# A change to a kernel

A Trainium2 kernel in Tile for eight cores. Each change is traced through the code before it is run; then its result is given, and at the end why.

## The inputs

From the reference program:

~~~python
kernel_name = 'mk_macaron_d1_jaxref_r4_ecf8da'
~~~

The reference program's inputs, by name, type and shape, before any split over the cores:

~~~text
L0_attn_x: bfloat16 [2, 1024, 512]
L0_attn_w_q: bfloat16 [512, 512]
L0_attn_w_k: bfloat16 [512, 512]
L0_attn_w_v: bfloat16 [512, 512]
L0_attn_w_o: bfloat16 [512, 512]
L0_ffn_weight: bfloat16 [512, 512]
L0_ffn_bias: bfloat16 [512]
L0_ffn_ln_gamma: bfloat16 [512]
L0_ffn_ln_beta: bfloat16 [512]
~~~

## The kernel

This version passes the check below.

~~~python
import numpy as np
import ml_dtypes
import concourse.bass as bass
from concourse.bass_isa import ReduceOp as RO
import concourse.tile as tile
from concourse import mybir
from concourse.libnrt import ArmIdentity
from concourse.kernels.custom_comms.operand import get_peer_info
BF = mybir.dt.bfloat16
F32 = mybir.dt.float32
I16 = mybir.dt.int16
I32 = mybir.dt.int32
AF = mybir.ActivationFunctionType
AL = mybir.AluOpType
AX = mybir.AxisListType
ET = mybir.EngineType
SHIFT = 35.0
L_LO = 1e-25
L_HI = 1e33
LN_EPS = 1e-5
EPS_LL = 1e-10 / (1.0 + 1e-5)
HALF_LL = 0.5 * (1.0 + 1e-5) ** -0.5
SLOT = (0, 2, 1, 3)
SCALE = float(1.0 / np.sqrt(32.0))
def input_shard_spec():
    heads = (("core_b", "hbm"), None)
    return {
        "L0_attn_x": ("core_a", None, None),
        "L0_attn_w_q": heads,
        "L0_attn_w_k": heads,
        "L0_attn_w_v": heads,
    }
def _constants():
    ident = np.eye(128, dtype=np.float32)
    rot = np.zeros((128, 128), np.float32)
    for p in range(128):
        if p % 32 < 16:
            rot[p + 16, p] = -1.0
        else:
            rot[p - 16, p] = 1.0
    t = np.arange(1024, dtype=np.float32)
    inv = (1.0 / 10000.0 ** (np.arange(0, 32, 2, dtype=np.float32) / np.float32(32))).astype(np.float32)
    fr = np.outer(t, inv)
    emb = np.concatenate([fr, fr], -1)
    cos = np.tile(np.cos(emb).T, (4, 1))
    sin = np.tile(np.sin(emb).T, (4, 1))
    bf = ml_dtypes.bfloat16
    return (
        np.concatenate([ident, rot], 1).astype(bf),
        np.concatenate([cos, sin], 1).astype(np.float32),
    )
_BY = {}
for _k in range(128):
    _a = ArmIdentity(_k, n=128)
    _BY[_a.logical] = _a
def _peer(arm, r):
    dst = _BY[arm.logical - arm.logical % 8 + r].pa
    return get_peer_info(arm.pa, dst)
def kernel(tc, ins, outs):
    nc = tc.nc
    ident_np, trig_np = _constants()
    cst_d = nc.inline_tensor(ident_np, name="cst_tab")
    trig_d = nc.inline_tensor(trig_np, name="trig_tab")
    x_d = ins["L0_attn_x"][0]
    out_d = outs[0]
    with (
        tc.sbuf_pool(name="cpool", bufs=1) as cp,
        tc.sbuf_pool(name="wpool", bufs=1) as wp,
        tc.sbuf_pool(name="stat", bufs=4) as sp,
        tc.sbuf_pool(name="work", bufs=3) as wk,
        tc.sbuf_pool(name="probs", bufs=4) as pb,
        tc.psum_pool(name="psum", bufs=2) as pp,
    ):
        gat = [cp.tile([128, 4, 4, 128], BF, name="gat0"), cp.tile([128, 2, 4, 4, 64], BF, name="gat1")]
        PW = [128, 64, 64]
        crecv = [cp.tile([128, 4, PW[p]], BF, name=f"crecv{p}") for p in range(3)]
        yrecv = [cp.tile([128, 4 if p else 8, 512], BF, name=f"yrecv{p}") for p in range(3)]
        frecv = cp.tile([1, 8, 16], F32, name="frecv")
        crecv_x = cp.tile([128, 4, 256], BF, name="crecv_x")
        yrecv_x = cp.tile([128, 8, 2, 512], BF, name="yrecv_x")
        pid = nc.sync.partition_id()
        with tc.collective(
            replica_groups=[list(range(8))],
            shared_outs=[b[:] for b in (*gat, *crecv, *yrecv, frecv, crecv_x, yrecv_x)],
            sems=14,
        ) as cc:
            g_sem, c_sem, y_sem = cc.sems[0:2], cc.sems[2:5], (cc.sems[5:7], cc.sems[7:9], cc.sems[9:11])
            f_sem, cx_sem, yx_sem, g2_sem, g3_sem = cc.sems[11], c_sem[0], y_sem[0], cc.sems[12], cc.sems[13]
            def group_send(jobs, with_flag=False):
                total, ftotal = {}, set()
                for arm in tc.SwitchCoreId([ET.Pool], n=128):
                    me = arm.logical % 8
                    g, j = me // 4 * 4, me % 4
                    order = (j ^ 2, j ^ 3, j ^ 1, j) if SLOT[j] < 2 else (j ^ 1, j, j ^ 2, j ^ 3)
                    for k, (dst_of, src_of, recvs) in enumerate(jobs):
                        for r in order:
                            info = _peer(arm, g + r)
                            sem = next(sem for sem, senders, _ in recvs if j in senders)
                            cc.remote_dma(
                                dst_of(j), src_of(r), remote_sem=sem,
                                pid=info.peer_pid, routing_id=info.peer_routing_id,
                                dma_engine_mask=info.peer_dma_mask,
                            )
                        for q, (_, senders, _) in enumerate(recvs):
                            inc = sum(
                                bin(_peer(_BY[arm.logical - me + g + x], me).peer_dma_mask).count("1") for x in senders
                            )
                            total.setdefault((k, q), set()).add(inc)
                    if with_flag:
                        finc = 0
                        for r in range(8):
                            info = _peer(arm, r)
                            cc.remote_dma(
                                frecv[:, me, :], flag[:], remote_sem=f_sem, pid=info.peer_pid,
                                routing_id=info.peer_routing_id, dma_engine_mask=info.peer_dma_mask,
                            )
                            finc += bin(_peer(_BY[arm.logical - me + r], me).peer_dma_mask).count("1")
                        ftotal.add(finc)
                for k, (_, _, recvs) in enumerate(jobs):
                    for q, (sem, _, bufs) in enumerate(recvs):
                        assert len(total[k, q]) == 1, total
                        cc.wait_inc(sem, total[k, q].pop(), acquire=bufs, expected_ns=2200)
                if with_flag:
                    assert len(ftotal) == 1, ftotal
                    cc.wait_inc(f_sem, ftotal.pop(), acquire=[frecv[:]], expected_ns=2200)
            region = tc.manual_schedule(engines={ET.PE, ET.Activation, ET.DVE, ET.Pool})
            region.__enter__()
            wf = wp.tile([128, 4, 512], BF, name="wf")
            wv_ = ins["L0_ffn_weight"].rearrange("(o p) f -> p o f", p=128)
            cst = cp.tile([128, 256], BF, name="cst")
            nc.scalar.dma_start(out=wf[:, 0:2, :], in_=wv_[:, 0:2, :])
            nc.scalar.dma_start(out=wf[:, 2:4, :], in_=wv_[:, 2:4, :])
            nc.scalar.dma_start(out=cst[:], in_=cst_d[:, :])
            nc.scalar.preload_act_table_set("natural_log_exp_and_others")
            xs = cp.tile([128, 2, 512], BF, name="xs")
            j = pid % 4
            nc.sync.dma_start(out=xs[:, 0, :], in_=x_d[bass.ds((j % 2) * 256 + (j // 2) * 128, 128), :])
            nc.sync.dma_start(out=xs[0:64, 1, :], in_=x_d[bass.ds(j * 64 + 512, 64), :])
            nc.sync.dma_start(out=xs[64:128, 1, :], in_=x_d[bass.ds(j * 64 + 768, 64), :])
            gb = cp.tile([8, 128], BF, name="gb")
            nc.sync.dma_start(out=gb[0:4, :], in_=ins["L0_ffn_ln_gamma"].rearrange("(a p) -> a p", p=128))
            nc.sync.dma_start(out=gb[4:8, :], in_=ins["L0_ffn_ln_beta"].rearrange("(a p) -> a p", p=128))
            brow0 = cp.tile([1, 512], BF, name="brow0")
            nc.sync.dma_start(out=brow0[:], in_=ins["L0_ffn_bias"].rearrange("(a p) -> a p", a=1))
            wqkv = wp.tile([128, 3, 512], BF, name="wqkv")
            for i, n in enumerate(("L0_attn_w_k", "L0_attn_w_q", "L0_attn_w_v")):
                nc.sync.dma_start(out=wqkv[:, i, :], in_=ins[n][:, :])
            trig = cp.tile([128, 2, 1024], F32, name="trig")
            tv = trig_d[:, :].rearrange("p (a t) -> p a t", a=2)
            wo = wp.tile([128, 4, 512], BF, name="wo")
            nc.sync.dma_start(out=trig[:, :, 0:512], in_=tv[:, :, 0:512])
            nc.sync.dma_start(out=wo[:], in_=ins["L0_attn_w_o"].rearrange("(o p) f -> p o f", p=128))
            nc.sync.dma_start(out=trig[:, :, 512:1024], in_=tv[:, :, 512:1024])
            ident = cst[:, 0:128]
            rot = cst[:, 128:256]
            ones_f = cp.tile([128, 128], F32, name="ones_f")
            nc.vector.memset(ones_f[:], 1.0)
            ones_b = cp.tile([128, 128], BF, name="ones_b")
            nc.vector.memset(ones_b[:], 1.0)
            warm = cp.tile([128, 512], BF, name="warm_rhs")
            nc.vector.memset(warm[:], 0.0)
            eps_ll = cp.tile([128, 1], F32, name="eps_ll")
            nc.vector.memset(eps_ll[:], EPS_LL)
            eps_ln = cp.tile([128, 1], F32, name="eps_ln")
            nc.vector.memset(eps_ln[:], LN_EPS)
            nshift = cp.tile([128, 1], F32, name="nshift")
            nc.vector.memset(nshift[:], -SHIFT)
            mrow = cp.tile([128, 2, 128], BF, name="mrow")
            nc.gpsimd.memset(mrow[:], 0.0)
            nc.gpsimd.memset(mrow[:, 0, 64:128], 1.0)
            nc.gpsimd.memset(mrow[:, 1, 0:64], -1.0e30)
            vaug = cp.tile([128, 8, 4, 33], BF, name="vaug")
            nc.gpsimd.memset(vaug[:, :, :, 32:33], 1.0)
            def moments(src):
                n = src.shape[0]
                st = sp.tile([n, 6], F32, name="st", tag=f"st{n}")
                mv = sp.tile([n, 2], F32, name="mv", tag=f"mv{n}")
                nc.vector.bn_stats(st[:], src)
                nc.vector.bn_aggr(mv[:], st[:])
                return mv
            def rstd(mv, eps):
                n = mv.shape[0]
                rs = sp.tile([n, 1], F32, name="rs", tag=f"rs{n}")
                lnv = sp.tile([n, 1], F32, name="lnv", tag=f"lnv{n}")
                nc.scalar.activation(lnv[:], mv[:, 1:2], AF.Ln, bias=eps[0:n])
                nc.scalar.activation(rs[:], lnv[:], AF.Exp, scale=-0.5)
                return rs
            def ln_stats(src, eps):
                mv = moments(src)
                return mv, rstd(mv, eps)
            def dummy(n, where=None):
                if where is None:
                    where = pp.tile([128, 512], F32, name="warm", tag="big")[:]
                for _ in range(n):
                    nc.tensor.matmul(where, ones_b[:], warm[:], start=True, stop=True)
            def normed(src, mv, rs, tag):
                n = src.shape[0]
                xn = wk.tile([n, 512], BF, name="xn", tag=f"{tag}{n}", bufs=2)
                nc.vector.tensor_scalar(
                    out=xn[:], in0=src, scalar1=mv[:, 0:1], scalar2=rs[:], op0=AL.subtract, op1=AL.mult
                )
                return xn
            def transposed(xn, tag="m"):
                n = xn.shape[0]
                ps = pp.tile([128, 4, n], BF, name="t_ps", tag=tag)
                for ft in range(4):
                    nc.tensor.transpose(ps[:, ft, :], xn[:, ft * 128 : ft * 128 + 128], ident[0:n, 0:n])
                return ps
            def parts(xn, split, tag="m"):
                n = xn.shape[0]
                out = []
                for a, b in ((0, split), (split, 4)):
                    ps = pp.tile([128, b - a, n], BF, name="t_ps", tag=tag)
                    for ft in range(a, b):
                        nc.tensor.transpose(ps[:, ft - a, :], xn[:, ft * 128 : ft * 128 + 128], ident[0:n, 0:n])
                    out.append(ps)
                return out
            def normed_parts(src, mv, rs, split, tag):
                n = src.shape[0]
                xn = wk.tile([n, 512], BF, name="xn", tag=f"{tag}{n}", bufs=2)
                for c in (slice(0, 128 * split), slice(128 * split, 512)):
                    nc.vector.tensor_scalar(
                        out=xn[:, c], in0=src[:, c], scalar1=mv[:, 0:1], scalar2=rs[:], op0=AL.subtract, op1=AL.mult
                    )
                return xn
            brow = cp.tile([1, 512], BF, name="brow")
            nc.gpsimd.tensor_scalar(out=brow[:], in0=brow0[:], scalar1=0.5, scalar2=None, op0=AL.mult)
            asum = cp.tile([128, 3], F32, name="asum")
            junk = [wk.tile([128, 1024], BF, name=f"junk{i}", tag=f"junk{i}", bufs=1) for i in range(2)]
            wt_ps = []
            def w_transposes(os_):
                for o in os_:
                    for ft in range(4):
                        nc.tensor.transpose(
                            wt_ps[ft // 2][:, ft % 2, o * 128 : o * 128 + 128],
                            wf[:, o, ft * 128 : ft * 128 + 128], ident,
                        )
            def xt_evac(xt_ps):
                xt = wk.tile([128, 4, 128], BF, name="xt", tag="xt", bufs=2)
                for ft in range(4):
                    nc.scalar.activation(
                        xt[:, ft, :], xt_ps[:, ft, :], AF.Identity, scale=gcol[:, ft : ft + 1],
                        bias=gcol[:, 4 + ft : 5 + ft],
                    )
                return xt
            def ffn1(t, xt):
                for ft in range(4):
                    nc.tensor.matmul(ys[t][:], xt[:, ft, :], wt[:, ft, :], start=False, stop=(ft == 3))
            wti = wp.tile([128, 4, 512], I16, name="wti")
            wt = wp.tile([128, 4, 512], BF, name="wt")
            wT = wp.tile([128, 3, 4, 128], BF, name="wT")
            wR = wp.tile([128, 2, 4, 128], BF, name="wR")
            x1 = cp.tile([128, 2, 512], BF, name="x1")
            xn2t = [cp.tile([128, 4, 128], BF, name="xn2t0"), cp.tile([128, 2, 4, 64], BF, name="xn2t1")]
            g_job = [
                (lambda s: gat[0][:, SLOT[s]], lambda r: xn2t[0][:],
                 [(g_sem[0], (0, 2), [gat[0][:, 0:2]]), (g2_sem, (1, 3), [gat[0][:, 2:4]])]),
                (lambda s: gat[1][:, 0, s], lambda r: xn2t[1][:, 0], [(g_sem[1], range(4), [gat[1][:, 0]])]),
                (lambda s: gat[1][:, 1, s], lambda r: xn2t[1][:, 1], [(g3_sem, range(4), [gat[1][:, 1]])]),
            ]
            def rotated(i):
                src = wT[:, i].rearrange("p f (h a k) -> p (f h) a k", a=2, k=16)
                dst = wR[:, i].rearrange("p f (h a k) -> p (f h) a k", a=2, k=16)
                nc.vector.tensor_scalar(
                    out=dst[:, :, 0, :], in0=src[:, :, 1, :], scalar1=-1.0, scalar2=None, op0=AL.mult
                )
                nc.vector.tensor_copy(dst[:, :, 1, :], src[:, :, 0, :])
            ys = [pp.tile([128, 512], F32, name="y", tag="o") for _ in range(2)]
            spare = ys[1][:]
            dummy(7, spare)
            wt_ps += [pp.tile([128, 2, 512], BF, name="wt_ps", tag="big") for _ in range(2)]
            nc.scalar.activation(
                junk[0][:], wf[:, 0:2, :].rearrange("p a f -> p (a f)"), AF.Abs, accum_out=asum[:, 0:1]
            )
            nc.scalar.activation(junk[1][:, 0:512], wf[:, 2, :], AF.Abs, accum_out=asum[:, 1:2])
            nc.vector.tensor_reduce(
                out=asum[:, 2:3], in_=wf[:, 3, :], axis=AX.X, op=AL.add, apply_absolute_value=True
            )
            w_transposes((0, 1))
            mv0, rs0 = ln_stats(xs[:, 0, :], eps_ll)
            tot = pp.tile([128, 4], F32, name="tot", tag="m")
            nc.tensor.matmul(tot[:, 0:3], ones_f[:], asum[:], start=True, stop=True)
            w_transposes((2, 3))
            winv = cp.tile([128, 3], F32, name="winv")
            nc.vector.tensor_reduce(out=winv[:, 2:3], in_=tot[:, 0:3], axis=AX.X, op=AL.add)
            nc.vector.tensor_scalar(
                out=winv[:, 0:1], in0=winv[:, 2:3], scalar1=float(1.0 / (512 * 512)), scalar2=1e-5,
                op0=AL.mult, op1=AL.add,
            )
            nc.vector.reciprocal(winv[:, 1:2], winv[:, 0:1])
            gb_ps = pp.tile([128, 8], BF, name="gb_ps", tag="m")
            nc.tensor.transpose(gb_ps[:], gb[:], cst[0:8, 0:8])
            nc.tensor.matmul(ys[0][:], ident, xs[:, 0, :], start=True, stop=False)
            gcol = cp.tile([128, 8], F32, name="gcol")
            nc.vector.tensor_scalar(out=gcol[:, 0:4], in0=gb_ps[:, 0:4], scalar1=HALF_LL, scalar2=None, op0=AL.mult)
            nc.vector.tensor_scalar(out=gcol[:, 4:8], in0=gb_ps[:, 4:8], scalar1=0.5, scalar2=None, op0=AL.mult)
            for ft in range(2, 4):
                nc.scalar.activation(wti[:, ft, :], wt_ps[1][:, ft % 2, :], AF.Copy, scale=winv[:, 1:2])
            xn = normed(xs[:, 0, :], mv0, rs0, "xn")
            for ft in range(2):
                nc.vector.tensor_scalar(
                    out=wti[:, ft, :], in0=wt_ps[0][:, ft, :], scalar1=winv[:, 1:2], scalar2=None, op0=AL.mult,
                )
            dummy(1, spare)
            xt_ps = parts(xn, 2)
            dummy(4, spare)
            nc.tensor.matmul(ys[0][:], ones_b[0:1, :], brow[:], start=False, stop=False)
            def clip(ft):
                nc.vector.tensor_scalar(
                    out=wt[:, ft, :], in0=wti[:, ft, :], scalar1=-1.0, scalar2=1.0, op0=AL.max, op1=AL.min
                )
            xt = wk.tile([128, 4, 128], BF, name="xt", tag="xt", bufs=2)
            for ft in range(2):
                nc.scalar.activation(
                    xt[:, ft, :], xt_ps[0][:, ft, :], AF.Identity, scale=gcol[:, ft : ft + 1],
                    bias=gcol[:, 4 + ft : 5 + ft],
                )
            clip(0)
            clip(1)
            for ft in range(2, 4):
                nc.vector.tensor_scalar(
                    out=xt[:, ft, :], in0=xt_ps[1][:, ft - 2, :], scalar1=gcol[:, ft : ft + 1],
                    scalar2=gcol[:, 4 + ft : 5 + ft], op0=AL.mult, op1=AL.add,
                )
            clip(2)
            clip(3)
            dummy(1, spare)
            for ft in range(4):
                nc.tensor.matmul(ys[0][:], xt[:, ft, :], wt[:, ft, :], start=False, stop=(ft == 3))
            woT = wp.tile([128, 4, 512], BF, name="woT")
            woC = wp.tile([128, 4, 512], BF, name="woC")
            x1C = cp.tile([128, 512], BF, name="x1C")
            wtg = wp.tile([128, 4, 512], BF, name="wtg")
            bcol = cp.tile([128, 4, 128], BF, name="bcol")
            nc.gpsimd.tensor_copy(
                bcol[:], gcol[:, 4:8].rearrange("p (a b) -> p a b", b=1).to_broadcast([128, 4, 128])
            )
            zb = cp.tile([128, 512], F32, name="zb")
            zb2 = cp.tile([128, 256], F32, name="zb2")
            cmb = cp.tile([128, 4], BF, name="cmb")
            x1m = cp.tile([128, 1], BF, name="x1m")
            def prep_wo(half):
                w_ps = pp.tile([128, 2, 512], BF, name="wo_ps", tag="m")
                for o in range(4):
                    for f in range(2):
                        ft = 2 * half + f
                        nc.tensor.transpose(
                            w_ps[:, f, o * 128 : o * 128 + 128], wo[:, o, ft * 128 : ft * 128 + 128], ident
                        )
                return half, w_ps
            def evac_wo(state):
                half, w_ps = state
                nc.vector.tensor_copy(woT[:, 2 * half : 2 * half + 2, :], w_ps[:])
            def mean_wo():
                cm_ps = pp.tile([128, 4], F32, name="cm_ps", tag="m")
                for ft in range(4):
                    for o in range(4):
                        nc.tensor.matmul(
                            cm_ps[:, ft : ft + 1], wo[:, o, ft * 128 : ft * 128 + 128], ones_b[:, 0:1],
                            start=(o == 0), stop=(o == 3),
                        )
                cm = sp.tile([128, 4], F32, name="cm")
                nc.vector.tensor_scalar(out=cm[:], in0=cm_ps[:], scalar1=1.0 / 512, scalar2=None, op0=AL.mult)
                nc.gpsimd.tensor_copy(cmb[:], cm[:])
                return cm
            def prep_bias():
                nc.tensor.matmul(ys[1][:], ones_b[0:1, :], brow[:], start=True, stop=False)
                for ft in range(4):
                    nc.tensor.matmul(ys[1][:], bcol[:, ft, :], wt[:, ft, :], start=False, stop=(ft == 3))
            prep_bias()
            mv1 = moments(xs[:, 1, :])
            rs1 = rstd(mv1, eps_ll)
            mv2 = moments(ys[0][:])
            xn = normed(xs[:, 1, :], mv1, rs1, "xn")
            rs2 = rstd(mv2, eps_ln)
            xn2 = normed_parts(ys[0][:], mv2, rs2, 3, "xn2")
            xt_ps = transposed(xn, "big")
            w_ps = pp.tile([128, 4, 4, 128], BF, name="w_ps", tag="big")
            for i in range(3):
                for ft in range(4):
                    nc.tensor.transpose(w_ps[:, i, ft, :], wqkv[:, i, ft * 128 : ft * 128 + 128], ident)
            xt = wk.tile([128, 4, 128], BF, name="xt", tag="xt", bufs=2)
            def xt_part(fts):
                for ft in fts:
                    nc.scalar.activation(
                        xt[:, ft, :], xt_ps[:, ft, :], AF.Identity, scale=gcol[:, ft : ft + 1],
                        bias=gcol[:, 4 + ft : 5 + ft],
                    )
            nc.scalar.copy(zb[:], ys[1][:])
            xt_part((0, 1))
            xt2_ps = parts(xn2, 3)
            nc.scalar.copy(xn2t[0][:, 0:3, :], xt2_ps[0][:])
            xt_part((2, 3))
            nc.vector.tensor_copy(xn2t[0][:, 3:4, :], xt2_ps[1][:])
            def prep_weight(fts):
                for ft in fts:
                    nc.gpsimd.tensor_scalar(
                        out=wtg[:, ft, :], in0=wt[:, ft, :], scalar1=gcol[:, ft : ft + 1], scalar2=None, op0=AL.mult
                    )
            prep_weight((0, 1, 2))
            group_send(g_job[0:1])
            nc.tensor.matmul(ys[1][:], ident, xs[:, 1, :], start=True, stop=False)
            nc.tensor.matmul(ys[1][:], ones_b[0:1, :], brow[:], start=False, stop=False)
            w0 = prep_wo(0)
            ffn1(1, xt)
            nc.vector.tensor_copy(wT[:, 0], w_ps[:, 0])
            rotated(0)
            nc.vector.tensor_copy(wT[:, 1], w_ps[:, 1])
            nc.scalar.copy(wT[:, 2], w_ps[:, 2])
            nc.scalar.copy(x1[:, 0, :], ys[0][:])
            def centre_wo(cm):
                for ft in range(4):
                    nc.vector.tensor_scalar(
                        out=woC[:, ft, :], in0=woT[:, ft, :], scalar1=cm[:, ft : ft + 1], scalar2=None,
                        op0=AL.subtract,
                    )
            def centre_x1():
                mv = moments(x1[:, 1, :])
                nc.vector.tensor_scalar(
                    out=x1C[:], in0=x1[:, 1, :], scalar1=mv[:, 0:1], scalar2=None, op0=AL.subtract
                )
                nc.vector.tensor_copy(x1m[:], mv[:, 0:1])
            rotated(1)
            evac_wo(w0)
            mv3 = moments(ys[1][:])
            rs3 = rstd(mv3, eps_ln)
            nmr = sp.tile([128, 1], F32, name="nmr")
            nc.vector.tensor_scalar(
                out=nmr[:], in0=mv3[:, 0:1], scalar1=rs3[:], scalar2=-1.0, op0=AL.mult, op1=AL.mult
            )
            xn2b = wk.tile([128, 512], BF, name="xn", tag="xn2128", bufs=2)
            nc.scalar.activation(xn2b[:], ys[1][:], AF.Identity, scale=rs3[:], bias=nmr[:])
            def send_tile1():
                xt2_ps = transposed(xn2b, "o")
                for k in range(2):
                    nc.scalar.copy(xn2t[1][:, k], xt2_ps[:, :, 64 * k : 64 * k + 64])
                nc.vector.tensor_copy(x1[:, 1, :], ys[1][:])
                group_send(g_job[1:3])
            qk = [cp.tile([128, 1024], BF, name="kT"), cp.tile([128, 1024], BF, name="qT")]
            kT, qT = qk
            pend = {}
            def proj(which, g):
                ps = pp.tile([128, 2, 256], F32, name="pj", tag="m" if g else "big")
                for a, w in enumerate((wT,) if g else (wT, wR)):
                    for ft in range(4):
                        if g < 2:
                            tok = gat[0][:, 2 * g : 2 * g + 2, ft, :]
                        else:
                            tok = gat[1][:, g - 2, :, ft, :]
                        nc.tensor.matmul(ps[:, a, :], w[:, which, ft, :], tok, start=(ft == 0), stop=(ft == 3))
                if g:
                    sb = wk.tile([128, 256], BF, name="pj_sb", tag="pj_sb")
                    if g == 1:
                        nc.scalar.copy(sb[:], ps[:, 0, :])
                    else:
                        nc.vector.tensor_copy(sb[:], ps[:, 0, :])
                    pend[which, g] = (ps, sb)
                else:
                    pend[which, g] = (ps, None)
            def rope(which, g):
                ps, sb = pend.pop((which, g))
                cs = slice(256 * g, 256 * g + 256)
                if sb is not None:
                    nc.tensor.matmul(ps[:, 1, :], rot, sb[:], start=True, stop=True)
                tmp = wk.tile([128, 2, 256], F32, name="tmp", tag="tmp")
                nc.vector.tensor_tensor(out=tmp[:], in0=ps[:, 0:2, :], in1=trig[:, :, cs], op=AL.mult)
                eng = nc.gpsimd if which == 0 else nc.vector
                eng.tensor_tensor(out=qk[which][:, cs], in0=tmp[:, 0, :], in1=tmp[:, 1, :], op=AL.add)
            def vproj(g, n=2):
                ps = pp.tile([128, 4, 128], F32, name="vps", tag="o" if g < 2 else "m")
                for k in range(n):
                    for ft in range(4):
                        if g < 2:
                            nc.tensor.matmul(
                                ps[:, k, :], gat[0][:, 2 * g + k, ft, :], wT[:, 2, ft, :],
                                start=(ft == 0), stop=(ft == 3),
                            )
                            continue
                        for b in range(2):
                            nc.tensor.matmul(
                                ps[64 * b : 64 * b + 64, k, :],
                                gat[1][:, g - 2, 2 * k + b, ft, :],
                                wT[:, 2, ft, :], start=(ft == 0), stop=(ft == 3),
                            )
                for k in range(0, n, 2):
                    nc.vector.tensor_copy(
                        vaug[:, 2 * g + k : 2 * g + k + 2, :, 0:32],
                        ps[:, k : k + 2, :].rearrange("p k (h d) -> p k h d", h=4),
                    )
            PIECES = [[(0, 1), (2, 3)], [(4, 5)], [(6, 7)]]
            ctxT = [cp.tile([128, 256 * len(g)], BF, name=f"ctxT{p}") for p, g in enumerate(PIECES)]
            CHUNKS = {
                (0, 1): [[0, 1]], (2, 3): [[0, 1], [2, 3]], (4, 5): [[0, 1], [2, 3], [4, 5]],
                (6, 7): [[0, 1], [2, 3], [4, 5], [6, 7]],
            }
            UNITS = [(grp, kts, pair) for grp in CHUNKS for kts in CHUNKS[grp] for pair in range(2)]
            o_tiles = {}
            probs = {}
            def scores(i):
                grp, kts, pair = UNITS[i]
                s_ps = pp.tile([128, 2, 512], F32, name="s_ps", tag="big")
                segs = []
                col = 0
                for kt in kts:
                    qs = [q for q in grp if q >= kt]
                    n = 128 * len(qs)
                    for hh in range(2):
                        h = 2 * pair + hh
                        hp = slice(32 * h, 32 * h + 32)
                        kc = kT[hp, kt * 128 : kt * 128 + 128]
                        c0, q0 = col, qs[0] * 128
                        if kt in grp:
                            nc.tensor.matmul(
                                s_ps[:, hh, col : col + 128], mrow[hp.start : hp.start + 1, 0, :],
                                mrow[hp.start : hp.start + 1, 1, :], start=True, stop=False,
                            )
                            nc.tensor.matmul(
                                s_ps[:, hh, col : col + 128], kc, qT[hp, q0 : q0 + 128], start=False, stop=True
                            )
                            c0, q0 = c0 + 128, q0 + 128
                        if c0 < col + n:
                            nc.tensor.matmul(
                                s_ps[:, hh, c0 : col + n], kc, qT[hp, q0 : (qs[-1] + 1) * 128], start=True, stop=True
                            )
                    for q in qs:
                        segs.append((kt, q, col))
                        col += 128
                pt = pb.tile([128, 2, 512], BF, name="pt", tag="pt")
                nc.scalar.activation(pt[:, :, 0:col], s_ps[:, :, 0:col], AF.Exp, bias=nshift[:], scale=SCALE)
                probs[i] = (pt, segs)
            def open_bank(grp):
                if grp not in o_tiles:
                    bank = pp.tile([128, 512], F32, name="o_ps", tag="o")
                    o_tiles[grp] = [bank[:, 0:264].rearrange("p (a h d) -> p a h d", a=2, h=4), 0, bank]
            def weigh(i):
                grp, kts, pair = UNITS[i]
                open_bank(grp)
                o_ps = o_tiles[grp][0]
                total = 4 * sum(q + 1 for q in grp)
                pt, segs = probs.pop(i)
                for kt, q, c0 in segs:
                    for hh in range(2):
                        h = 2 * pair + hh
                        k = o_tiles[grp][1]
                        nc.tensor.matmul(
                            o_ps[:, grp.index(q), h, :], pt[:, hh, c0 : c0 + 128], vaug[:, kt, h, :],
                            start=(k == 0), stop=(k == total - 1),
                        )
                        o_tiles[grp][1] += 1
            def keep_warm(grp, n):
                open_bank(grp)
                for _ in range(n):
                    nc.tensor.matmul(
                        o_tiles[grp][2][:, 264:512], ones_b[:], warm[:, 0:248], start=o_tiles[grp][1] == 0,
                        stop=o_tiles[grp][1] == 0,
                    )
            def to_ctx(cq, dst):
                n = cq.shape[1]
                c_ps = pp.tile([128, n, 128], BF, name="c_ps", tag="m")
                for i in range(n):
                    nc.tensor.transpose(c_ps[:, i, :], cq[:, i, :], ident)
                nc.vector.tensor_copy(dst.rearrange("p (n t) -> p n t", n=n), c_ps[:])
            eq = cp.tile([128, 4, 8], BF, name="eq")
            flag = cp.tile([1, 16], F32, name="flag")
            def normalise(k):
                grp = (2 * k, 2 * k + 1)
                o_ps = o_tiles[grp][0]
                ls = o_ps[:, :, :, 32:33]
                rl = sp.tile([128, 2, 4, 1], F32, name="rl", tag="rl")
                nc.vector.reciprocal(rl[:], ls)
                cq = wk.tile([128, 2, 4, 32], BF, name="cq", tag="cq")
                nc.vector.tensor_tensor(
                    out=cq[:], in0=o_ps[:, :, :, 0:32], in1=rl[:].to_broadcast([128, 2, 4, 32]), op=AL.mult
                )
                pend["n", k], pend["l", k] = cq, rl
            def check_sums(k):
                rl = pend.pop(("l", k))
                lc = sp.tile([128, 2, 4, 1], F32, name="lc", tag="lc")
                nc.vector.tensor_scalar(
                    out=lc[:], in0=rl[:], scalar1=1.0 / L_LO, scalar2=1.0 / L_HI, op0=AL.min, op1=AL.max
                )
                nc.vector.tensor_tensor(
                    out=eq[:, k].rearrange("p (a b c) -> p a b c", a=2, c=1), in0=lc[:], in1=rl[:], op=AL.is_equal
                )
            def context(k):
                cq = pend.pop(("n", k))
                p = max(k - 1, 0)
                to_ctx(
                    cq[:].rearrange("p a h d -> p a (h d)"),
                    ctxT[p][:, 256 * (k % 2) : 256 * (k % 2) + 256] if p == 0 else ctxT[p][:],
                )
            def exact():
                ctx_x = cp.tile([128, 4, 256], BF, name="ctx_x")
                vd = cp.tile([128, 8, 128], BF, name="vd")
                nc.gpsimd.tensor_copy(vd[:].rearrange("p k (h d) -> p k h d", h=4), vaug[:, :, :, 0:32])
                for q in range(8):
                    qm = wk.tile([128, 4, 128], BF, name="qm", tag="qm", bufs=2)
                    nc.gpsimd.memset(qm[:], 0.0)
                    for h in range(4):
                        hp = slice(32 * h, 32 * h + 32)
                        nc.gpsimd.tensor_copy(qm[hp, h, :], qT[hp, 128 * q : 128 * q + 128])
                    sc = wk.tile([128, 8, 512], F32, name="sc", tag="sc", bufs=1)
                    pt = wk.tile([128, 8, 512], BF, name="ptx", tag="ptx", bufs=1)
                    top = wk.tile([128, 512], F32, name="top", tag="top", bufs=1)
                    for kt in range(q + 1):
                        st = pp.tile([128, 4, 128], F32, name="sT", tag="big")
                        nc.tensor.matmul(st[:], kT[:, 128 * kt : 128 * kt + 128], qm[:], start=True, stop=True)
                        nc.scalar.copy(sc[:, kt, :], st[:].rearrange("p h t -> p (h t)"))
                        if kt == q:
                            nc.vector.memset(
                                sc[64:128, kt, :].rearrange("p (h t) -> p h t", h=4)[:, :, 0:64], -1.0e30
                            )
                        if kt == 1:
                            nc.vector.tensor_tensor(out=top[:], in0=sc[:, 0, :], in1=sc[:, 1, :], op=AL.max)
                        elif kt:
                            nc.vector.tensor_tensor(out=top[:], in0=top[:], in1=sc[:, kt, :], op=AL.max)
                    mx = wk.tile([128, 512], F32, name="mx", tag="mx", bufs=1)
                    nc.gpsimd.partition_all_reduce(mx[:], top[:] if q else sc[:, 0, :], 128, RO.max)
                    c2 = pp.tile([128, 4, 128], F32, name="c2", tag="m")
                    ls = wk.tile([128, 512], F32, name="ls", tag="ls", bufs=1)
                    for kt in range(q + 1):
                        nc.vector.tensor_tensor(out=sc[:, kt, :], in0=sc[:, kt, :], in1=mx[:], op=AL.subtract)
                        nc.scalar.activation(pt[:, kt, :], sc[:, kt, :], AF.Exp, scale=SCALE)
                        nc.tensor.matmul(
                            c2[:].rearrange("p h t -> p (h t)"), vd[:, kt, :], pt[:, kt, :],
                            start=(kt == 0), stop=(kt == q),
                        )
                        if kt == 0:
                            nc.vector.tensor_copy(ls[:], pt[:, 0, :])
                        else:
                            nc.vector.tensor_tensor(out=ls[:], in0=ls[:], in1=pt[:, kt, :], op=AL.add)
                    l2 = wk.tile([128, 4, 128], F32, name="l2", tag="l2", bufs=1)
                    nc.gpsimd.partition_all_reduce(l2[:].rearrange("p h t -> p (h t)"), ls[:], 128, RO.add)
                    r2 = wk.tile([128, 4, 128], F32, name="r2", tag="r2", bufs=1)
                    nc.vector.reciprocal(r2[:], l2[:])
                    for h in range(4):
                        hp = slice(32 * h, 32 * h + 32)
                        if q < 4:
                            to, shape = ctx_x[hp, SLOT[q], 0:128], lambda a: a
                        else:
                            r, col = 2 * (q % 2), 128 + 64 * (q // 2 - 2)
                            to, shape = ctx_x[hp, r : r + 2, col : col + 64], lambda a: a.rearrange("p (a t) -> p a t", a=2)
                        nc.vector.tensor_tensor(out=to, in0=shape(c2[hp, h, :]), in1=shape(r2[hp, h, :]), op=AL.mult)
                return ctx_x
            def piece_job(p):
                w = PW[p]
                def mine(r):
                    r = r if p else SLOT[r]
                    return ctxT[p][:, r * w : r * w + w]
                return (lambda s: crecv[p][:, s, :], mine, [(c_sem[p], range(4), [crecv[p][:]])])
            def project(cr, t, part, o=None):
                if part == 0:
                    o = pp.tile([128, 512], F32, name="op", tag="o")
                    nc.tensor.matmul(o[:], ident, x1[:, t, :], start=True, stop=False)
                for s in ((0, 1), (2, 3))[part]:
                    nc.tensor.matmul(o[:], cr[:, s, :], woT[:, s, :], start=False, stop=(s == 3))
                return o
            def tail_moments(o):
                mv = moments(o[:])
                return o, mv
            def tail_scale(state):
                o, mv = state
                return o, mv, rstd(mv, eps_ll)
            def tail_norm(state):
                o, mv, rs = state
                return o, normed(o[:], mv, rs, "xn")
            def tail_res(state):
                x2z = wk.tile([128, 512], F32, name="x2z", tag="x2z", bufs=2)
                nc.vector.tensor_tensor(out=x2z[:], in0=state[0][:], in1=zb[:], op=AL.add)
                return x2z
            def tail_in(state):
                o, xn = state
                xt_ps = transposed(xn)
                xt = wk.tile([128, 4, 128], BF, name="xt", tag="xt", bufs=2)
                nc.vector.tensor_copy(xt[:], xt_ps[:])
                return pp.tile([128, 512], F32, name="y2", tag="o"), xt
            def tail_mm(state, fts):
                y, xt = state
                for ft in fts:
                    nc.tensor.matmul(y[:], xt[:, ft, :], wtg[:, ft, :], start=(ft == 0), stop=(ft == 3))
            def tail_out(state, x2z):
                y, xt = state
                yo = wk.tile([128, 512], BF, name="yo", tag="yo128", bufs=2)
                for c in (slice(0, 256), slice(256, 512)):
                    nc.vector.tensor_tensor(out=yo[:, c], in0=y[:, c], in1=x2z[:, c], op=AL.add)
                return yo
            def split_bias():
                nc.gpsimd.tensor_copy(zb2[0:64, :], zb[0:64, 0:256])
                nc.gpsimd.tensor_copy(zb2[64:128, :], zb[64:128, 256:512])
            def project_of(p, part, o=None):
                return project(crecv[p], 0, part, o)
            def residual_T(p, hf):
                ps = pp.tile([128, 2, 512], F32, name="x_ps", tag="big")
                for f in range(2):
                    cs = slice(128 * (2 * hf + f), 128 * (2 * hf + f) + 128)
                    nc.tensor.matmul(
                        ps[:, 0, 64 * f : 64 * f + 64], x1C[:, cs], cst[:, 64 * (p - 1) : 64 * p],
                        start=(f == 0), stop=False,
                    )
                return ps
            def project_T(p, hf, ps=None):
                ps = residual_T(p, hf) if ps is None else ps
                for f in range(2):
                    cs = slice(128 * (2 * hf + f), 128 * (2 * hf + f) + 128)
                    for r in range(4):
                        nc.tensor.matmul(
                            ps[:, 0, 64 * f : 64 * f + 64], woC[:, r, cs], crecv[p][:, r, :],
                            start=False, stop=(f == 1 and r == 3),
                        )
                return ps
            def centred(x_ps, both):
                xT = wk.tile([128, 4, 64], BF, name="xT", tag="xT", bufs=2)
                sq = wk.tile([128, 4, 64], BF, name="sq", tag="sq", bufs=2)
                for k in range(2):
                    h = slice(2 * k, 2 * k + 2)
                    src = x_ps[k][:, 0, 0:128].rearrange("p (a b) -> p a b", a=2)
                    if both or k:
                        nc.scalar.copy(xT[:, h, :], src)
                        nc.scalar.activation(sq[:, h, :], src, AF.Square)
                    else:
                        nc.vector.tensor_copy(xT[:, h, :], src)
                        nc.vector.tensor_tensor(out=sq[:, h, :], in0=xT[:, h, :], in1=xT[:, h, :], op=AL.mult)
                return xT, sq
            HV = (slice(0, 64), slice(64, 128))
            def means(p):
                m_ps = pp.tile([128, 1], F32, name="m_ps", tag="o")
                for hv in HV:
                    nc.tensor.matmul(m_ps[hv], cst[:, 64 * (p - 1) : 64 * p], x1m[:], start=True, stop=False)
                for r in range(4):
                    for hv in HV:
                        nc.tensor.matmul(m_ps[hv], crecv[p][:, r, :], cmb[:, r : r + 1], start=False, stop=(r == 3))
                mean = sp.tile([128, 1], F32, name="mean", tag="mean64")
                nc.scalar.copy(mean[:], m_ps[:])
                return mean
            def residual(xT):
                o = pp.tile([128, 256], F32, name="op", tag="m")
                for f in range(2):
                    for k, hv in enumerate(HV):
                        nc.tensor.matmul(
                            o[hv, 128 * f : 128 * f + 128], xT[:, 2 * k + f, :], ident, start=True, stop=True
                        )
                return o
            def row_scale(sq, x_ps):
                v_ps = x_ps[0][:, 1, 0:1]
                for ft in range(4):
                    for hv in HV:
                        nc.tensor.matmul(v_ps[hv], sq[:, ft, :], ones_b[:, 0:1], start=(ft == 0), stop=(ft == 3))
                lnv = sp.tile([128, 1], F32, name="lnv", tag="lnv64")
                rs = sp.tile([128, 1], F32, name="rs", tag="rs64")
                nc.scalar.activation(lnv[:], v_ps, AF.Ln, scale=1.0 / 512, bias=eps_ll[:])
                nc.scalar.activation(rs[:], lnv[:], AF.Exp, scale=-0.5)
                return rs
            def ffn2(xT, rs, o, mean):
                z = wk.tile([128, 256], F32, name="z", tag="z", bufs=2)
                nc.vector.scalar_tensor_tensor(
                    out=z[:], in0=o[:], scalar=mean[:], in1=zb2[:], op0=AL.add, op1=AL.add
                )
                yo = wk.tile([128, 256], BF, name="yo", tag="yo64", bufs=2)
                y = pp.tile([128, 256], F32, name="y2", tag="o")
                for ft in range(4):
                    for k, hv in enumerate(HV):
                        nc.tensor.matmul(
                            y[hv, :], xT[:, ft, :], wtg[:, ft, 256 * k : 256 * k + 256], start=(ft == 0), stop=(ft == 3)
                        )
                nc.vector.scalar_tensor_tensor(out=yo[:], in0=y[:], scalar=rs[:], in1=z[:], op0=AL.mult, op1=AL.add)
                return yo
            def send_out(p, yo):
                for arm in tc.SwitchCoreId([ET.Pool] if p else [ET.Pool, ET.SP], n=128):
                    me = arm.logical % 8
                    info = _peer(arm, 0)
                    if p == 0 and me == 0:
                        nc.sync.dma_start(out=out_d[0, 0 : PW[0], :], in_=yo[:])
                        continue
                    slot = me if p else me // 4 * 4 + SLOT[me % 4]
                    for h, hv in enumerate(HV):
                        cs = slice(256 * h, 256 * h + 256)
                        if p:
                            dst, src = yrecv[p][HV[slot % 2], slot // 2, cs], yo[hv, :]
                        else:
                            dst, src = yrecv[p][:, slot, cs], yo[:, cs]
                        cc.remote_dma(
                            dst, src, remote_sem=y_sem[p][me // 4], pid=info.peer_pid,
                            routing_id=info.peer_routing_id, dma_engine_mask=info.peer_dma_mask,
                        )
            def store_out(p, batches=(0, 1), part=None):
                t0 = (0, 512, 768)[p]
                n = 2 if p else 4
                for arm in tc.SwitchCoreId([ET.Pool, ET.SP], n=128):
                    if arm.logical % 8:
                        continue
                    for b in batches:
                        lo = 0 if p else 1 - b
                        inc = sum(
                            bin(_peer(_BY[arm.logical + 4 * b + r], 0).peer_dma_mask).count("1")
                            for r in range(lo, 4)
                        )
                        inc *= 2
                        got = yrecv[p][:, n * b + lo : n * b + n, :]
                        if part != 1:
                            cc.wait_inc(y_sem[p][b], inc, acquire=[got])
                        g0, g1 = (lo, n) if part is None else (lo, lo + 1) if part == 0 else (lo + 1, n)
                        dst = out_d[b, t0 + 128 * g0 : t0 + 128 * g1, :]
                        nc.sync.dma_start(
                            out=dst.rearrange("(j p) f -> p j f", p=128), in_=yrecv[p][:, n * b + g0 : n * b + g1, :]
                        )
            H = {}
            fill = {
                0: lambda: (proj(1, 2), proj(0, 2), prep_weight((3,)), split_bias()),
                1: lambda: (rope(1, 2), rope(0, 2)),
                2: lambda: (H.update(w=prep_wo(1)), normalise(0), check_sums(0), evac_wo(H["w"])),
                3: lambda: vproj(2),
                4: lambda: context(0),
                5: lambda: (normalise(1), proj(1, 3)),
                6: lambda: (check_sums(1), rope(1, 3)),
                7: lambda: proj(0, 3),
                8: lambda: (rope(0, 3), H.update(a=project_of(0, 0))),
                9: lambda: (
                    project_of(0, 1, H["a"]), H.update(a=tail_moments(H["a"])), H.update(x=tail_res(H["a"])),
                ),
                10: lambda: H.update(a=tail_scale(H["a"])),
                11: lambda: (normalise(2), vproj(3), H.update(a=tail_norm(H["a"]))),
                12: lambda: (context(2), group_send([piece_job(1)]), H.update(cm=mean_wo())),
                14: lambda: (
                    tail_mm(H["a"], (2, 3)), centre_x1(), send_out(0, tail_out(H["a"], H["x"])), centre_wo(H["cm"]),
                ),
                16: lambda: keep_warm((6, 7), 1),
                17: lambda: keep_warm((6, 7), 2),
            }
            mid = {
                6: lambda: (context(1), group_send([piece_job(0)])),
                13: lambda: H.update(a=tail_in(H["a"])),
                14: lambda: tail_mm(H["a"], (0, 1)),
            }
            proj(0, 0)
            proj(1, 0)
            rope(0, 0)
            rope(1, 0)
            proj(0, 1)
            proj(1, 1)
            send_tile1()
            scores(0)
            rope(1, 1)
            scores(1)
            rope(0, 1)
            vproj(0, 4)
            scores(2)
            for i in range(len(UNITS)):
                if i + 3 < len(UNITS):
                    scores(i + 3)
                mid.get(i, lambda: None)()
                weigh(i)
                fill.get(i, lambda: None)()
            normalise(3)
            xpB = [project_T(1, hf) for hf in range(2)]
            xB, sqB = centred(xpB, True)
            store_out(0, (0,), 0)
            context(3)
            group_send([piece_job(2)])
            mB = means(1)
            store_out(0, (0,), 1)
            gate = cp.tile([1, 16], BF, name="gate")
            nc.sync.dma_start(out=gate[:], in_=ctxT[2][0:1, 0:16])
            store_out(0, (1,))
            check_sums(2)
            oB = residual(xB)
            rsB = row_scale(sqB, xpB)
            yB = ffn2(xB, rsB, oB, mB)
            xrC = [residual_T(2, hf) for hf in range(2)]
            send_out(1, yB)
            store_out(1, (1, 0))
            check_sums(3)
            x_ps = [project_T(2, hf, xr) for hf, xr in enumerate(xrC)]
            xC, sqC = centred(x_ps, False)
            mC = means(2)
            oC = residual(xC)
            rsC = row_scale(sqC, x_ps)
            yC = ffn2(xC, rsC, oC, mC)
            cnt = pp.tile([1, 32], F32, name="cnt", tag="o")
            nc.tensor.matmul(cnt[:], ones_b[:, 0:1], eq[:].rearrange("p a b -> p (a b)"), start=True, stop=True)
            bad = sp.tile([1, 1], F32, name="bad")
            nc.vector.tensor_reduce(out=bad[:], in_=cnt[:], axis=AX.X, op=AL.add)
            nc.vector.tensor_scalar(
                out=flag[:], in0=bad[:].to_broadcast([1, 16]), scalar1=4095.5, scalar2=None, op0=AL.is_lt
            )
            send_out(2, yC)
            cc.remote_dma_broadcast_einops(frecv[:], flag[:], remote_sem=f_sem, repeat="R p f -> S p R f")
            cc.wait_inc(f_sem, 16, acquire=[frecv[:]], expected_ns=2200)
            anybad = sp.tile([1, 1], F32, name="anybad")
            nc.vector.tensor_reduce(
                out=anybad[:], in_=frecv[:].rearrange("p a b -> p (a b)"), axis=AX.X, op=AL.add
            )
            flag_i = sp.tile([1, 1], I32, name="flag_i")
            nc.vector.tensor_copy(flag_i[:], anybad[:])
            store_out(2)
            v = nc.values_load(flag_i[:])
            with tc.If(v > 0):
                ctx_x = exact()
                group_send([(lambda s: crecv_x[:, s, :], lambda r: ctx_x[:, r, :], [(cx_sem, range(4), [crecv_x[:]])])])
                y_x = cp.tile([128, 2, 512], BF, name="y_x")
                for t in range(2):
                    cr = crecv_x[:, :, 128 * t : 128 * t + 128]
                    o = project(cr, t, 0)
                    project(cr, t, 1, o)
                    st = tail_in(tail_norm(tail_scale(tail_moments(o))))
                    x2z = tail_res((o,))
                    tail_mm(st, range(4))
                    yt = tail_out(st, x2z)
                    nc.vector.tensor_copy(y_x[:, t, :], yt[:])
                for arm in tc.SwitchCoreId([ET.Pool, ET.SP], n=128):
                    me = arm.logical % 8
                    info = _peer(arm, 0)
                    cc.remote_dma(
                        yrecv_x[:, me], y_x[:], remote_sem=yx_sem[me // 4], pid=info.peer_pid,
                        routing_id=info.peer_routing_id, dma_engine_mask=info.peer_dma_mask,
                    )
                    if me == 0:
                        for b in range(2):
                            inc = sum(
                                bin(_peer(_BY[arm.logical + 4 * b + r], 0).peer_dma_mask).count("1")
                                for r in range(4)
                            )
                            got = yrecv_x[:, 4 * b : 4 * b + 4]
                            cc.wait_inc(yx_sem[b], inc, acquire=[got])
                            for r in range(4):
                                t0 = 128 * SLOT[r]
                                nc.sync.dma_start(out=out_d[b, t0 : t0 + 128, :], in_=got[:, r, 0, :])
                            for t0, rows in ((512, 0), (768, 64)):
                                nc.sync.dma_start(
                                    out=out_d[b, t0 : t0 + 256, :].rearrange("(j p) f -> p j f", p=64),
                                    in_=got[rows : rows + 64, :, 1, :],
                                )
            region.__exit__(None, None, None)
~~~

## The check

Each version is built for the chip and then run in the instruction-level simulator with its race detector on. The run must end, and the outputs must be finite and agree with the reference within bounds. A version can fail by a data race, a semaphore race, a deadlock, NaN or inf, wrong values, a read of memory that it has not written, or a refusal by the build. The simulator fills memory that was never written with NaN and refuses most reads of bytes that still belong to an earlier tile. Tile gives a tile its slot at its first write; tiles of one tag take their slots in the order in which the code first writes them, while other ready work may be reordered; a deadlock over slots is found when the kernel is built.

## Change 1, to the kernel above

~~~diff
--- before.py
+++ after.py
@@ -85,7 +85,7 @@
             sems=14,
         ) as cc:
             g_sem, c_sem, y_sem = cc.sems[0:2], cc.sems[2:5], (cc.sems[5:7], cc.sems[7:9], cc.sems[9:11])
-            f_sem, cx_sem, yx_sem, g2_sem, g3_sem = cc.sems[11], c_sem[0], y_sem[0], cc.sems[12], cc.sems[13]
+            f_sem, cx_sem, yx_sem, g2_sem, g3_sem = cc.sems[11], c_sem[0], c_sem[1:3], cc.sems[12], cc.sems[13]
             def group_send(jobs, with_flag=False):
                 total, ftotal = {}, set()
                 for arm in tc.SwitchCoreId([ET.Pool], n=128):
@@ -880,7 +880,7 @@
             bad = sp.tile([1, 1], F32, name="bad")
             nc.vector.tensor_reduce(out=bad[:], in_=cnt[:], axis=AX.X, op=AL.add)
             nc.vector.tensor_scalar(
-                out=flag[:], in0=bad[:].to_broadcast([1, 16]), scalar1=4095.5, scalar2=None, op0=AL.is_lt
+                out=flag[:], in0=bad[:].to_broadcast([1, 16]), scalar1=5000.0, scalar2=None, op0=AL.is_lt
             )
             send_out(2, yC)
             cc.remote_dma_broadcast_einops(frecv[:], flag[:], remote_sem=f_sem, repeat="R p f -> S p R f")
~~~

### Trace

1. Hunk one: `yx_sem` becomes `c_sem[1:3]`, that is `cc.sems[3]` and `cc.sems[4]`, in place of `y_sem[0]` (`cc.sems[5:7]`). It is used only under `tc.If(v > 0)`. Hunk two: the threshold on `bad` for `flag` goes from 4095.5 to 5000.0. No tile, pool tag, shape or engine changes.

2. Threshold. `eq` is [128, 4, 8], so a ones matmul over 128 partitions, then a sum over 32 columns, gives at most 128*32 = 4096. 4096 < 5000, so `flag` is 1.0 in 16 places on every core. `frecv` holds 8*16 ones, `anybad` is 128, `flag_i` is 128, and `v > 0` holds on all eight cores. The branch is now always taken, by every core alike, so no core waits for a peer that skipped it.

3. Shape of the new name. `c_sem = cc.sems[2:5]` has three entries, and `[1:3]` gives two. `yx_sem[me // 4]` and `yx_sem[b]` use 0 and 1. `cx_sem` is `c_sem[0]`, so no overlap arises inside the branch.

4. Can a late `y_x` increment meet an old wait on core 0? `c_sem[1]` was waited for in `group_send([piece_job(1)])`, and `c_sem[2]` in `group_send([piece_job(2)])`. Both stand in the code before core 0's `remote_dma_broadcast_einops` of its flag. A peer reaches `yrecv_x` sends only after `cc.wait_inc(f_sem, 16, ...)`, whose 16 is two each from eight senders, core 0 included. If the waits sit on Pool, as the sends and `SwitchCoreId([ET.Pool], ...)` suggest, Pool's program order puts both before core 0's flag. Cores 4 to 7 on `c_sem[2]` are gated by the same flag. The old and new increments are separated.

5. Can old increments satisfy the new wait? `piece_job(1)` and `piece_job(2)` waits take the full sum over four senders, so nothing old remains in flight. The new wait asks for four more senders' masks: group 0 on `c_sem[1]`, group 1 on `c_sem[2]`. How `wait_inc` keeps its base value is not printed; `cx_sem` and the old `yx_sem` rely on the same facility. Only core 0 gets these extra increments, and only core 0 waits for them.

6. `cx_sem` now really runs. A peer's `crecv_x` send follows its `f_sem` wait, thus the receiver's flag, thus the receiver's `c_sem[0]` wait of piece 0. `crecv_x` has no earlier writer or reader.

7. `exact()`, first trip q = 0: only kt = 0; `top` is unwritten, but `top[:] if q else sc[:, 0, :]` avoids it. q = 1: kt = 1 writes `top` as a max of two. q = 7: kt 0 to 7, all of `sc` written before the subtraction. Keys 64:128 against queries 0:64 get -1e30 on the diagonal, matching `mrow`; their exponent gives 0. The maximum is subtracted, so each sum is at least about 1 and the reciprocal is finite.

8. Heads: `qm` is zero outside rows `hp`, so the 128-deep matmul gives one head per block. `c2` is [h d, h t] and only `c2[hp, h, :]` is read. Its 512 fp32 columns fill one bank; each operand pair starts at the same partition.

9. Token placement: q = 2 goes to `SLOT[2]` = 1, and core 1 loads x at row 256. q = 5 goes to r = 2, column 128, two halves to ranks 2 and 3, rows 640 and 704, as `j * 64 + 512` gives. q = 7 goes to ranks 2 and 3 at column 192, rows 896 and 960. The final stores use `SLOT[r]` and 64-row blocks alike.

10. Operands of the tail: `x1`, `woT` (both halves through `evac_wo`), `wtg` (four `prep_weight` columns) and `zb` are written before and stay in bufs=1 pools. The centred copies are separate tiles. Is `zb` the right bias? It is copied from `ys[1]` after `prep_bias`, as the normal tile 0 uses.

11. Second writes to `out_d`: `store_out` and the branch both issue on SP to overlapping rows. The Trainium skill's DMA page says one queue does not order two DMAs, so the completion wait must come from Tile's tracking of `out_d`, which records WAW pairs. That closes it if tracking covers the kernel outputs.

12. Forecast: the riskiest new access is the reuse of `c_sem[2]` by cores 4 to 7, closed by `cc.wait_inc(f_sem, 16, ...)`. The newly run fallback computes the same function with sound indices. What remains is unseen: semaphore bookkeeping and the output overwrite. A pass is expected.

Verdict before the run: it passes the check (chance of passing: 72 in 100).

### Result

The version passed the check.

## Why change 1 passed

A near version failed with a semaphore race:

~~~text
concourse.bass_interp.WorkerRaceCondition: Worker process crashed during simulation: 1 (exit code 1)
Worker 1 raised bass_rust.SemaphoreRace: core 0 (I-6254) increments semaphore 106:collective_5_88 from 96 to 112 and is ordered neither after SP (I-16780)'s wait for it >= 96 nor after core 2 (I-3491) (incremented it to 16), core 2 (I-3492) (incremented it to 32), core 1 (I-3489) (incremented it to 48), core 3 (I-3493) (incremented it to 64), core 1 (I-3490) (incremented it to 80), core 3 (I-3494) (incremented it to 96), which that wait counted: on hardware it may land first and be what that wait saw instead.
~~~

From that version to this one:

~~~diff
--- before.py
+++ after.py
@@ -86,5 +86,5 @@
         ) as cc:
             g_sem, c_sem, y_sem = cc.sems[0:2], cc.sems[2:5], (cc.sems[5:7], cc.sems[7:9], cc.sems[9:11])
-            f_sem, cx_sem, yx_sem, g2_sem, g3_sem = cc.sems[11], c_sem[0], y_sem[0], cc.sems[12], cc.sems[13]
+            f_sem, cx_sem, yx_sem, g2_sem, g3_sem = cc.sems[11], c_sem[0], c_sem[1:3], cc.sems[12], cc.sems[13]
             def group_send(jobs, with_flag=False):
                 total, ftotal = {}, set()
~~~

The weakest place is the reuse of an earlier semaphore by the fallback's `yrecv_x` sends. With `scalar1=5000.0` the count, at most 128*32 = 4096, always sets the flag, so these sends always run.

In the near version `yx_sem[0]` was `y_sem[0][0]`. Its earlier count on core 0 is 96: six sends of 16 from cores 1, 2 and 3. Its dependents are SP stores of `yrecv[0]`, and the flag is not computed from those stores. The message shows core 0's increment from 96 to 112 (its `y_x` send to itself, because `send_out(0, ...)` makes no remote send on core 0) ordered after neither SP's wait nor the six counted increments.

Now `yx_sem` is `c_sem[1:3]`. By default `cc.wait_inc` executes nothing; users of the acquired buffers wait. For `crecv[1]` and `crecv[2]` the users are PE matmuls in `project_T` and `means`. They stand before `nc.tensor.matmul(cnt[:], ...)` on PE, whose result makes `flag`. Every core reads core 0's flag through `frecv` before it sends `y_x`. Each earlier count takes all four senders, so no old increment is left outside the wait. The rule deciding it is the checker's: a later increment must be ordered after an earlier wait, or after the increments which that wait counted.

On a chip. No chip run of this version is shown, and a pass in the simulator leaves that open.

The trace in hindsight. Steps 4 and 5 decided it: the flag separates old from new increments, and all four senders are counted. Step 4's basis is wrong: "If the waits sit on Pool" fails, because `wait_inc` holds no engine by default. The waits fall on users of `crecv[1]` and `crecv[2]`, here PE matmuls ahead of the `cnt` matmul; the conclusion survives. Step 12's "closed by `cc.wait_inc(f_sem, 16, ...)`" is incomplete for the same reason: the flag's PE ancestry must be added. The trace did not ask why `y_sem[0]`, with SP dependents, lacked that path. Step 5 left semaphore bookkeeping open and step 11 left Tile's tracking of `out_d` open; the run met neither fault, in the simulator only. These numbers recount correctly: 4096, 128, rows 640, 704, 896 and 960.

To carry over. When a semaphore is reused for a later remote send, find which engine's reads carry the earlier `wait_inc`, and check that the signal permitting the new send is computed after those reads, or that the new increment is ordered after the increments which that wait counted. An SP store that does not feed the signal gives no such order.
